# A change to a kernel

A Trainium2 kernel in Tile. Each change is traced through the code before it is run; then its result is given, and at the end why.

## The inputs

From the reference program:

~~~python
kernel_name = 'mk_prb_d1_jaxref_r2_1632b0'
~~~

The reference program's inputs, by name, type and shape:

~~~text
L0_attn_x: float32 [8, 1024, 512]
L0_attn_wq: float32 [512, 16, 32]
L0_attn_wk: float32 [512, 16, 32]
L0_attn_wv: float32 [512, 16, 32]
L0_attn_wo: float32 [512, 512]
L0_attn_omega: float32 [128, 32]
L0_attn_ln1_g: float32 [512]
L0_attn_ln1_b: float32 [512]
L0_attn_w1: float32 [512, 2048]
L0_attn_b1: float32 [2048]
L0_attn_w2: float32 [2048, 512]
L0_attn_b2: float32 [512]
L0_attn_ln2_g: float32 [512]
L0_attn_ln2_b: float32 [512]
L0_ffn_W_r: float32 [512, 512]
L0_ffn_W_k: float32 [512, 512]
L0_ffn_W_v: float32 [512, 512]
L0_ffn_mu_r: float32 [512]
L0_ffn_mu_k: float32 [512]
~~~

## The kernel

This version passes the check below. Lines that stand in the diff are not repeated here, as marked.

~~~python
import math
from contextlib import ExitStack
import concourse.bass as bass
import concourse.tile as tile
from concourse import mybir
from concourse.masks import make_identity
from concourse._compat import with_exitstack
F32 = mybir.dt.float32
F16 = mybir.dt.float16
I32 = mybir.dt.int32
AF = mybir.ActivationFunctionType
ALU = mybir.AluOpType
AX = mybir.AxisListType
PSUM = bass.MemoryType.PSUM
DRAM = bass.MemoryType.DRAM
NB, S, D = 8, 1024, 512
H, HK, M = 16, 32, 128
# ... lines 18 to 23 stand in the diff
SV = 16.0
SU = 16.0
SG = 16.0
SKA = 4.0
KSC = 32.0 ** -0.25
EPSP = 0.375
LNA = math.log(EPSP / (1e-6 * 128.0 ** 0.5))
# ... lines 31 to 36 stand in the diff
    nc = tc.nc
    const = ctx.enter_context(tc.tile_pool(name="const", bufs=1))
    dram = ctx.enter_context(tc.tile_pool(name="dram", bufs=1, space=DRAM))
    ident = const.tile([128, 128], F32)
    make_identity(nc, ident)
    ident16 = const.tile([128, 128], F16)
    nc.vector.tensor_copy(ident16, ident)
    xn_d = [dram.tile([128, D], F32, name=f"xnd{i}") for i in range(NB * 8)]
    at_d = [dram.tile([128, D], F32, name=f"atd{i}") for i in range(NB * 8)]
    ff_d = [dram.tile([128, D], F32, name=f"ffd{i}") for i in range(NB * 8)]
    def split_w(pool, dst_h, dst_l, src, scale=SW, tag="e"):
        st = pool.tile([128, 512], F32, name="wst", tag=tag, bufs=4 if tag == "e" else 3)
# ... lines 49 to 55 stand in the diff
        mv = sm([128, n, 2], "mv")
        for i, t in enumerate(ts):
            st = pool.tile([128, 6], F32, name="bst" + tag, tag="bst" + tag)
            nc.vector.bn_stats(st, t)
            nc.vector.bn_aggr(mv[:, i, :], st)
        v = sm([128, n], "va")
        nc.vector.tensor_scalar(v, mv[:, :, 1], eps, None, ALU.add)
        y = sm([128, n], "rs")
        yi = y.bitcast(I32)
# ... lines 65 to 86 stand in the diff
        nc.gpsimd.memset(ones16, 1.0)
        o3 = sp.tile([96, 128], F32, tag="e", bufs=4, name="o3")
        nc.sync.dma_start(out=o3, in_=om3)
        omf = sp.tile([96, 128], F16, tag="e", bufs=4, name="omf")
        nc.scalar.activation(omf, o3, AF.Copy, scale=SU)
        oml = sp.tile([96, 128], F16, tag="e", bufs=4, name="oml")
        nc.vector.scalar_tensor_tensor(oml, o3, SU, omf, ALU.mult, ALU.subtract)
        oms = wp.tile([99, 128], F16)
        nc.gpsimd.memset(oms[96:99, :], -SU * SU)
        nc.vector.tensor_copy(oms[0:64, :], omf[0:64, :])
        nc.vector.tensor_copy(oms[64:96, :], oml[64:96, :])
        ee = wp.tile([96, 32], F16)
        nc.vector.memset(ee[64:96, :], 0.0)
        nc.vector.tensor_copy(ee[0:32, :], ident16[0:32, 0:32])
        nc.vector.tensor_copy(ee[32:64, :], ident16[32:64, 32:64])
        mur = wp.tile([128, 4], F32)
        nc.sync.dma_start(out=mur, in_=mu_r)
        muk = wp.tile([128, 4], F32)
        nc.sync.dma_start(out=muk, in_=mu_k)
        W = {}
# ... lines 107 to 118 stand in the diff
        kst = {}
        qst = {}
        kvp = {}
        kvz = {}
        ots = {}
        def L(b, j):
# ... lines 125 to 158 stand in the diff
                for a, w in ((0, 0), (0, 1), (1, 0)):
                    nc.tensor.matmul(
                        ps, sel_s(stat[a], c), sel_m(mov[w], c), start=(n == 0), stop=(n == 11)
                    )
# ... lines 163 to 174 stand in the diff
            nc.vector.scalar_tensor_tensor(v[:, :, 33:65], p3, sc, v[:, :, 0:32], ALU.mult, ALU.subtract)
        def proj_a(kind, b, u):
            blk, g = divmod(u, NG)
# ... lines 178 to 190 stand in the diff
            ud = stk[kind, b, u]
            sk = st([99, 4, BLK], F16, "sk" + kind, 3 if kind == "q" else 2)
            for r, z in ((0, 0), (32, 1), (64, 0)):
                nc.sync.dma_start(
                    out=sk[r:r + 32, :, :], in_=ud[:, z, :].rearrange("(j k) t -> k j t", j=4)
                )
            stk[kind, b, u] = sk
        def half_sq(kind, sk):
            ub = ptr.tile([128, 4, 4, 32], F32, name="ub", tag="tr")
            for t in range(4):
                for h in range(4):
                    nc.tensor.matmul(
                        ub[:, t, h, :], sk[0:96, h, t * 128:(t + 1) * 128], ee, start=True, stop=True
                    )
            sqs = st([128, 16, 32], F32, "e", 4)
            nc.scalar.activation(sqs, ub.rearrange("p t h k -> p (t h) k"), AF.Square, scale=1.0 / SU)
            sq = st([128, 16], F32, "sq")
            nc.vector.tensor_reduce(sq, sqs, AX.X, ALU.add)
            return sq
        def proj_tok(sk, t):
            pj = ppj.tile([128, 4, 128], F32, name="pj", tag="pj")
            for h in range(4):
                nc.tensor.matmul(
                    pj[:, h, :], sk[0:96, h, t * 128:(t + 1) * 128], oms[0:96, :], start=True, stop=True
                )
            return pj
        def KB(b, u):
            sk = stk["k", b, u]
            sq = half_sq("k", sk)
            nsq = st([128, 16], F32, "nsq", 1)
# ... lines 221 to 226 stand in the diff
                bi = st([128, 4], F32, "bik", 4)
                nc.vector.scalar_tensor_tensor(
                    bi, mx, -1.0 / (SU * SU), nsq[:, t * 4:t * 4 + 4], ALU.mult, ALU.add
                )
                e = st([128, 4, 128], F32, "e", 4)
                for h in range(4):
                    nc.scalar.activation(
                        e[:, h, :], pj[:, h, :], AF.Exp, bias=bi[:, h:h + 1], scale=1.0 / (SU * SU)
                    )
                nc.vector.tensor_scalar(e, e, EPSP, None, ALU.add)
                eh = st([128, 4, 128], F16, "ekh", 4)
                if t < KH_ACT:
                    nc.scalar.copy(eh, e)
                else:
                    nc.vector.tensor_copy(eh, e)
                el = st([128, 4, 128], F16, "ekl", 4)
                nc.gpsimd.tensor_tensor(el, e, eh, ALU.subtract)
                kst[b, u].append((eh, el))
        def KC(b, u):
# ... lines 246 to 251 stand in the diff
                    hh = g * 4 + h
                    nc.tensor.matmul(
                        ac[:, h, :], eh[:, h, :], v[:, hh, :], start=(t == 0 and h == 0), stop=False,
                        skip_group_check=True,
                    )
                    nc.tensor.matmul(
                        ac[:, h, 0:33], el[:, h, :], v[:, hh, 0:33], start=False,
                        stop=(t == 3 and h == 3), skip_group_check=True,
                    )
            if blk == 0:
                kp = st([128, 4, 65], F32, f"kvp{g}", 1)
                nc.vector.tensor_copy(kp, ac)
                kvp[b, g] = kp
            else:
                kp = kvp[b, g]
                kt = st([128, 4, 65], F32, "kvt", 1)
                nc.vector.tensor_tensor(kt, kp, ac, ALU.add)
                nc.gpsimd.tensor_tensor(kt[:, :, 0:32], kt[:, :, 0:32], kt[:, :, 33:65], ALU.add)
                z = st([128, 4, 66], F16, f"kvz{g}", 1)
                nc.vector.tensor_scalar(z[:, :, 0:33], kt[:, :, 0:33], SKV, None, ALU.mult)
                kr = st([128, 4, 33], F32, "kvr", 1)
                nc.vector.scalar_tensor_tensor(
# ... lines 274 to 279 stand in the diff
                nc.scalar.activation(ep, sm[:, :, 33:66], AF.Copy, scale=EPSP / L11)
                nc.vector.scalar_tensor_tensor(ep, sm[:, :, 0:33], EPSP, ep, ALU.mult, ALU.add)
                kvz[b, g] = (z, ep)
        def QB(b, u):
            sk = stk["q", b, u]
# ... lines 285 to 290 stand in the diff
            nc.vector.tensor_scalar(c0, mx, 1.0 / (SU * SU), None, ALU.mult)
            c1 = st([128, 4, 4], F32, "c1", 1)
            nc.vector.scalar_tensor_tensor(
                c1, sq.rearrange("p (t h) -> p t h", t=4), 0.5, c0, ALU.mult, ALU.add
            )
            cc = st([128, 4, 3, 4], F16, "cc")
            nc.vector.tensor_copy(cc[:, :, 0, :], c1)
            c2 = st([128, 4, 4], F32, "c2", 1)
# ... lines 299 to 304 stand in the diff
            ct = st([12, BLK], F16, "ct", 1)
            nc.scalar.copy(ct, tp.rearrange("p t k -> p (t k)"))
            cd = dram.tile([12, BLK], F16, name="cd", tag="cd", bufs=4)
            nc.sync.dma_start(out=cd, in_=ct)
            nc.sync.dma_start(out=sk[96:99, :, :], in_=cd.rearrange("(a h) t -> a h t", h=4))
        def QC(b, u):
# ... lines 311 to 317 stand in the diff
                eh = st([128, BLK], F16, "eqh", 6)
                if h < QH_ACT:
                    nc.scalar.copy(eh, e)
                else:
                    nc.vector.tensor_copy(eh, e)
                el = st([128, BLK], F16, "eql", 6)
                nc.gpsimd.tensor_tensor(el, e, eh, ALU.subtract)
                r.append((eh, el))
            qst[b, u] = r
# ... lines 327 to 334 stand in the diff
                    eh, el = qst[b, u][h]
                    nc.tensor.matmul(
                        ac[:, h, :], eh[:, tt], z[:, h, :], start=True, stop=False, skip_group_check=True
                    )
                    nc.tensor.matmul(
                        ac[:, h, 0:33], el[:, tt], z[:, h, 0:33], start=False, stop=True,
                        skip_group_check=True,
                    )
                nm = st([128, 4, 33], F32, "nm", 2)
                nc.vector.scalar_tensor_tensor(nm, ac[:, :, 33:66], 1.0 / L11, ep, ALU.mult, ALU.add)
# ... lines 345 to 374 stand in the diff
        mixd = {}
        kact = {}
# ... lines 377 to 388 stand in the diff
                nc.gpsimd.tensor_tensor(df, xs[:, 1:HB + 1], xs[:, 0:HB], ALU.subtract)
                for nm, mu in (("k", muk), ("r", mur)):
                    xm = st([128, HB], F32, "xm", 2)
                    nc.vector.scalar_tensor_tensor(xm, df, mu[:, c:c + 1], xs[:, 0:HB], ALU.mult, ALU.add)
                    mh, ml = res[nm]
                    nc.scalar.copy(mh[:, c, :], xm)
                    nc.vector.tensor_tensor(ml[:, c, :], xm, mh[:, c, :], ALU.subtract)
            mixd[b, hb] = res
# ... lines 397 to 402 stand in the diff
                    mm3(ps[:, e, :], W["fk"], mixd[b, hb]["k"], lambda t, c: t[:, c, ds], lambda t, c: t[:, c, :])
                kr = st([128, 2, HB], F32, "kr", 1)
                nc.scalar.activation(kr, ps, AF.Relu, scale=SKA ** 0.5 / (SX * SW))
                nc.gpsimd.tensor_tensor(kr, kr, kr, ALU.mult)
                ks = slice(d2 * 2, d2 * 2 + 2)
                nc.scalar.copy(kh[:, ks, :], kr)
                nc.vector.tensor_tensor(kl[:, ks, :], kr, kh[:, ks, :], ALU.subtract)
        def ffn_r(b, j):
            hb, t = divmod(j, 2)
            ps = pmm.tile([128, 512], F32, name="psr", tag="mm")
            tt = slice(t * 128, (t + 1) * 128)
            mm3(ps, mixd[b, hb]["r"], W["fr"], lambda a, c: a[:, c, tt], lambda a, c: a[:, c, :])
            r = st([128, 512], F32, "rsg", 2)
            nc.scalar.activation(r, ps, AF.Tanh, scale=0.5 / (SX * SW))
            rr[b, j] = r
        def ffn_o(b, j):
            hb, t = divmod(j, 2)
            ps = pmm.tile([128, 512], F32, name="psf", tag="mm")
            tt = slice(t * 128, (t + 1) * 128)
            mm3(ps, kact[b, hb], W["fv"], lambda a, c: a[:, c, tt], lambda a, c: a[:, c, :])
            r = rr[b, j]
# ... lines 424 to 498 stand in the diff
                for a, w in ((0, 0), (0, 1), (1, 0)):
                    nc.tensor.matmul(
                        ps, sel_s(stat[a], c), sel_m(mov[w], c), start=(n == 0), stop=(n == 11)
# ... lines 502 to 536 stand in the diff
            gh = st([128, BLK], F16, "gh", 3)
            nc.vector.tensor_scalar(gh, g, SG, None, ALU.mult)
            gl = st([128, BLK], F16, "gl", 3)
            nc.vector.scalar_tensor_tensor(gl, g, SG, gh, ALU.mult, ALU.subtract)
            gel[n, fc] = (gh, gl)
        def mlp2(n, fc):
# ... lines 543 to 549 stand in the diff
                nc.tensor.matmul(a, gh[:, tt], w2l[:, fc, :], start=False, stop=False)
                nc.tensor.matmul(a, gl[:, tt], w2h[:, fc, :], start=False, stop=(fc == 15))
        def fin(n):
            ys = [x1s[n][t][0] for t in range(4)]
            for t in range(4):
                nc.vector.scalar_tensor_tensor(
                    ys[t], accs[n, t], 1.0 / (SG * SW), ys[t], ALU.mult, ALU.add
                )
            for t, (mean, rs) in enumerate(ln_stats(sp, ys, 1e-6, "F")):
                i = n * 4 + t
# ... lines 560 to 568 stand in the diff
                nc.vector.tensor_tensor(y, y, xi, ALU.add)
                nc.sync.dma_start(out=out[i * 128:(i + 1) * 128, :], in_=y)
        for t in range(4):
            pre(0, t)
        for n in range(NBK):
            for fc in range(17):
                if fc < 16:
                    mlp1(n, fc)
                if fc >= 1:
                    mlp2(n, fc - 1)
                if 6 <= fc < 10 and n + 1 < NBK:
                    pre(n + 1, fc - 6)
            fin(n)
_INS = [
    "x", "wq", "wk", "wv", "wo", "om3", "ln1_g", "ln1_b", "w1", "b1", "w2", "b2",
    "ln2_g", "ln2_b", "wr", "wkk", "wvv", "mu_r", "mu_k",
]
def kernel(**inputs):
    import numpy as np
    import concourse.bacc as bacc
    from concourse.bass_utils import run_bass_kernel_spmd
    a = {k: np.asarray(v) for k, v in inputs.items()}
    A = lambda n: a["L0_attn_" + n]
    Fn = lambda n: a["L0_ffn_" + n]
    data = {
        "x": A("x").reshape(NB * S, D),
        "wq": A("wq").reshape(D, D),
        "wk": A("wk").reshape(D, D),
        "wv": A("wv").reshape(D, D),
        "wo": A("wo"),
        "om3": np.concatenate([A("omega").T] * 3, axis=0),
        "ln1_g": A("ln1_g"),
        "ln1_b": A("ln1_b"),
        "w1": A("w1"),
        "b1": A("b1").reshape(16, 128).T,
        "w2": A("w2"),
        "b2": A("b2"),
        "ln2_g": A("ln2_g"),
        "ln2_b": A("ln2_b"),
        "wr": Fn("W_r").T,
        "wkk": Fn("W_k").T,
        "wvv": Fn("W_v").T,
        "mu_r": Fn("mu_r").reshape(4, 128).T,
        "mu_k": Fn("mu_k").reshape(4, 128).T,
    }
    nc = bacc.Bacc("TRN2", target_bir_lowering=False, num_devices=1)
    arrays, args = {}, []
    for name in _INS:
        v = np.ascontiguousarray(data[name])
        arrays[f"in_{name}"] = v
        args.append(
# ... lines 620 to 626 stand in the diff
~~~

## The check

Each version is built for the chip and then run in the instruction-level simulator with its race detector on. The run must end, and the outputs must be finite and agree with the reference within bounds. A version can fail by a data race, a semaphore race, a deadlock, NaN or inf, wrong values, a read of memory that it has not written, or a refusal by the build. The simulator fills memory that was never written with NaN and refuses most reads of bytes that still belong to an earlier tile. Tile gives a tile its slot at its first write; tiles of one tag take their slots in the order in which the code first writes them, while other ready work may be reordered; a deadlock over slots is found when the kernel is built.

## Change 1, to the kernel above

~~~diff
--- before.py
+++ after.py
@@ -18,6 +18,7 @@
 FF = 2048
 NG = 4
 BLK = 512
+XO = 16
 NBK = NB * S // BLK
 SX = 4.0
 SW = 256.0
@@ -31,6 +32,23 @@
 SKV = 2.0 ** -2 / (2.0 ** 15 * SV)
 L11 = 2.0 ** 11
 KH_ACT, QH_ACT = 2, 4
+EARLY = {
+    "v", "skk", "ekh", "ekl", "kvp0", "kvp1", "kvp2", "kvp3", "kvt", "kvr", "xt", "mxk", "bik", "nsq",
+}
+LOW = {"xb", "mhk", "mlk", "mhr", "mlr", "kh", "kl", "rsg", "xs", "df", "xm", "kr", "skq"}
+FD0, FDEF = 56, 8
+LANES = {
+    "L": (0.0, 0.2),
+    "big": (0.0, 0.13),
+    "QB": (0.0, 0.1),
+    "KB": (0.06, 0.17),
+    "QC": (0.5, 0.13),
+    "KC": (0.04, 0.17),
+    "QD": (0.02, 0.17),
+    "QE": (0.5, 0.2),
+    "pl": (0.9, 0.02),
+    "mix": (0.03, 0.17),
+}
 @with_exitstack
 def block_kernel(ctx, tc, x, wq, wk, wv, wo, om3, ln1_g, ln1_b, w1, b1, w2, b2,
                  ln2_g, ln2_b, wr, wkk, wvv, mu_r, mu_k, out):
@@ -49,7 +67,7 @@
         nc.sync.dma_start(out=st, in_=src)
         nc.scalar.activation(dst_h, st, AF.Copy, scale=scale)
         nc.vector.scalar_tensor_tensor(dst_l, st, scale, dst_h, ALU.mult, ALU.subtract)
-    def ln_stats(pool, ts, eps, tag):
+    def ln_stats(pool, ts, eps, tag, scale=1.0):
         n = len(ts)
         def sm(shape, nm, dt=F32):
             return pool.tile(shape, dt, name=nm + tag, tag=nm + tag)
@@ -65,22 +83,50 @@
         nc.vector.tensor_scalar(yi, v.bitcast(I32), 1, None, ALU.logical_shift_right)
         nc.vector.tensor_scalar(yi, yi, -1, 0x5F3759DF, ALU.mult, ALU.add)
         w = sm([128, n], "nw")
-        for _ in range(3):
+        for f in (1.0, 1.0, scale):
             nc.vector.tensor_tensor(w, v, y, ALU.mult)
             nc.vector.tensor_tensor(w, w, y, ALU.mult)
-            nc.vector.tensor_scalar(w, w, -0.5, 1.5, ALU.mult, ALU.add)
+            nc.vector.tensor_scalar(w, w, -0.5 * f, 1.5 * f, ALU.mult, ALU.add)
             nc.vector.tensor_tensor(y, y, w, ALU.mult)
         return [(mv[:, i, 0:1], y[:, i:i + 1]) for i in range(n)]
+    bctx = ctx.enter_context(ExitStack())
+    def load_mlp(pool, w1h, w1l, w2h, w2l):
+        def stage():
+            return pool.tile([128, 512], F32, name="wst", tag="wst", bufs=3)
+        for q in range(4):
+            for c in range(4):
+                stg = stage()
+                nc.sync.dma_start(out=stg, in_=w1[c * 128:(c + 1) * 128, q * 512:(q + 1) * 512])
+                s4 = stg.rearrange("p (f k) -> p f k", f=4)
+                qs = slice(q * 4, q * 4 + 4)
+                nc.scalar.activation(w1h[:, qs, c, :], s4, AF.Copy, scale=SW)
+                nc.vector.scalar_tensor_tensor(
+                    w1l[:, qs, c, :], s4, SW, w1h[:, qs, c, :], ALU.mult, ALU.subtract
+                )
+                yield
+            for fc in range(q * 4, q * 4 + 4):
+                stg = stage()
+                nc.sync.dma_start(out=stg, in_=w2[fc * 128:(fc + 1) * 128, :])
+                nc.scalar.activation(w2h[:, fc, :], stg, AF.Copy, scale=SW)
+                nc.vector.scalar_tensor_tensor(
+                    w2l[:, fc, :], stg, SW, w2h[:, fc, :], ALU.mult, ALU.subtract
+                )
+                yield
     with ExitStack() as actx:
+        early = ExitStack()
+        wL = actx.enter_context(tc.tile_pool(name="wL", bufs=1))
+        spL = actx.enter_context(tc.tile_pool(name="spL", bufs=2))
         wp = actx.enter_context(tc.tile_pool(name="wA", bufs=1))
         sp = actx.enter_context(tc.tile_pool(name="spA", bufs=2))
+        wE = early.enter_context(tc.tile_pool(name="wE", bufs=1, side="right"))
+        spE = early.enter_context(tc.tile_pool(name="spE", bufs=2, side="right"))
+        ptr = actx.enter_context(tc.tile_pool(name="ptr", bufs=2, space=PSUM))
+        ppj = actx.enter_context(tc.tile_pool(name="ppj", bufs=3, space=PSUM))
+        pac = actx.enter_context(tc.tile_pool(name="pac", bufs=1, space=PSUM))
         pmm = actx.enter_context(tc.tile_pool(name="pmm", bufs=2, space=PSUM))
-        ptr = actx.enter_context(tc.tile_pool(name="ptr", bufs=2, space=PSUM))
-        ppj = actx.enter_context(tc.tile_pool(name="ppj", bufs=2, space=PSUM))
-        pac = actx.enter_context(tc.tile_pool(name="pac", bufs=1, space=PSUM))
-        ppt = actx.enter_context(tc.tile_pool(name="ppt", bufs=1, space=PSUM))
         def st(shape, dt, name, bufs=2):
-            return sp.tile(shape, dt, name=name, tag=name, bufs=bufs)
+            pool = spE if name in EARLY else spL if name in LOW else sp
+            return pool.tile(shape, dt, name=name, tag=name, bufs=bufs)
         b15 = wp.tile([128, 1], F32)
         nc.gpsimd.memset(b15, LNA)
         ones16 = wp.tile([128, 128], F16)
@@ -107,12 +153,14 @@
         for nm, src in (
             ("v", wv), ("k", wk), ("q", wq), ("fk", wkk), ("fr", wr), ("fv", wvv), ("o", wo)
         ):
-            wh = wp.tile([128, 4, 512], F16, name="wh" + nm)
-            wl = wp.tile([128, 4, 512], F16, name="wl" + nm)
+            pool = wE if nm in "vkq" else wp if nm == "o" else wL
+            wh = pool.tile([128, 4, 512], F16, name="wh" + nm)
+            wl = pool.tile([128, 4, 512], F16, name="wl" + nm)
             for c in range(4):
                 split_w(sp, wh[:, c, :], wl[:, c, :], src[c * 128:(c + 1) * 128, :])
             W[nm] = (wh, wl)
         xblk = {}
+        xbt = {}
         xst = {}
         vt = {}
         stk = {}
@@ -125,34 +173,34 @@
             blk = j // 4
             i = b * 8 + j
             if j % 4 == 0:
-                xp = (
-                    st([128, 4, BLK + 1], F16, "xh", 2),
-                    st([128, 4, BLK + 1], F16, "xl", 2),
-                )
-                for z in range(2):
-                    if blk == 0:
-                        nc.gpsimd.memset(xp[z][:, :, 0:1], 0.0)
-                    else:
-                        nc.gpsimd.tensor_copy(xp[z][:, :, 0:1], xblk[b, blk - 1][z][:, :, BLK:BLK + 1])
-                xblk[b, blk] = xp
+                xb = st([128, 2, 4, XO + BLK], F16, "xb", 2)
+                if blk == 0:
+                    nc.gpsimd.memset(xb[:, :, :, XO - 1:XO], 0.0)
+                else:
+                    nc.gpsimd.tensor_copy(
+                        xb[:, :, :, XO - 1:XO], xbt[b, blk - 1][:, :, :, XO + BLK - 1:XO + BLK]
+                    )
+                xbt[b, blk] = xb
+                xblk[b, blk] = (xb[:, 0], xb[:, 1])
+            xb = xbt[b, blk]
             if j % 2 == 0:
                 ts = []
                 for k in range(2):
-                    xt = st([128, D], F32, "xt", 3)
+                    xt = st([128, D], F32, "xt", 4)
                     nc.sync.dma_start(out=xt, in_=x[(i + k) * 128:(i + k + 1) * 128, :])
                     ts.append(xt)
-                xst[b, j // 2] = list(zip(ts, ln_stats(sp, ts, 1e-5, "L")))
-            xh, xl = xblk[b, blk]
-            tt = slice((j % 4) * 128 + 1, (j % 4) * 128 + 129)
+                xst[b, j // 2] = list(zip(ts, ln_stats(spE, ts, 1e-5, "L", SX)))
+            tt = slice((j % 4) * 128 + XO, (j % 4) * 128 + XO + 128)
             xt, (mean, rs) = xst[b, j // 2][j % 2]
-            xn = st([128, D], F32, "xn")
+            xn = xt
             nc.vector.tensor_scalar(xn, xt, mean, rs, ALU.subtract, ALU.mult)
             nc.sync.dma_start(out=xn_d[i], in_=xn)
-            tp = ptr.tile([128, 4, 128], F32, name="tpx", tag="tr")
-            for c in range(4):
-                nc.tensor.transpose(tp[:, c, :], xn[:, c * 128:(c + 1) * 128], ident)
-            nc.scalar.activation(xh[:, :, tt], tp, AF.Copy, scale=SX)
-            nc.vector.scalar_tensor_tensor(xl[:, :, tt], tp, SX, xh[:, :, tt], ALU.mult, ALU.subtract)
+            hl = st([128, 2, D], F16, "u2", 3)
+            nc.scalar.copy(hl[:, 0, :], xn)
+            nc.gpsimd.tensor_tensor(hl[:, 1, :], xn, hl[:, 0, :], ALU.subtract)
+            nc.sync.dma_start(
+                out=xb[:, :, :, tt], in_=hl.rearrange("p z (c k) -> p (z c) k", c=4), transpose=True
+            )
         def mm3(ps, stat, mov, sel_s, sel_m):
             n = 0
             for c in range(4):
@@ -163,12 +211,12 @@
                     n += 1
         def V(b, j):
             xp = xblk[b, j // 4]
-            tt = slice((j % 4) * 128 + 1, (j % 4) * 128 + 129)
+            tt = slice((j % 4) * 128 + XO, (j % 4) * 128 + XO + 128)
             ps = pmm.tile([128, 512], F32, name="psv", tag="mm")
             mm3(ps, xp, W["v"], lambda t, c: t[:, c, tt], lambda t, c: t[:, c, :])
             v = st([128, H, 65], F16, "v", 8)
             vt[b, j] = v
-            nc.gpsimd.memset(v[:, :, 32:33], SV)
+            nc.gpsimd.memset(v[:, :, 32:33], 1.0)
             p3 = ps.rearrange("p (h k) -> p h k", h=H)
             sc = SV / (SX * SW)
             nc.scalar.activation(v[:, :, 0:32], p3, AF.Copy, scale=sc)
@@ -178,13 +226,13 @@
             ps = pmm.tile([128, 512], F32, name="psu", tag="mm")
             gs = slice(g * 128, (g + 1) * 128)
             mm3(
-                ps, W[kind], xblk[b, blk], lambda t, c: t[:, c, gs], lambda t, c: t[:, c, 1:BLK + 1]
+                ps, W[kind], xblk[b, blk], lambda t, c: t[:, c, gs], lambda t, c: t[:, c, XO:XO + BLK]
             )
             sc = KSC * SU / (SX * SW)
             u2 = st([128, 2, BLK], F16, "u2", 3)
             nc.scalar.activation(u2[:, 0, :], ps, AF.Copy, scale=sc)
             nc.vector.scalar_tensor_tensor(u2[:, 1, :], ps, sc, u2[:, 0, :], ALU.mult, ALU.subtract)
-            ud = dram.tile([128, 2, BLK], F16, name="ud", tag="ud" + kind, bufs=6)
+            ud = dram.tile([128, 2, BLK], F16, name="ud", tag="ud" + kind, bufs=8)
             nc.sync.dma_start(out=ud, in_=u2)
             stk[kind, b, u] = ud
         def proj_l(kind, b, u):
@@ -221,6 +269,7 @@
             nc.vector.tensor_scalar(nsq, sq, -0.5, LNA, ALU.mult, ALU.add)
             kst[b, u] = []
             for t in range(4):
+                yield
                 pj = proj_tok(sk, t)
                 mx = st([128, 4], F32, "mxk", 4)
                 nc.vector.tensor_reduce(mx, pj, AX.X, ALU.max)
@@ -246,6 +295,8 @@
             blk, g = divmod(u, NG)
             ac = pac.tile([128, 4, 65], F32, name="ackv", tag="ac")
             for t in range(4):
+                if t:
+                    yield
                 eh, el = kst[b, u][t]
                 v = vt[b, blk * 4 + t]
                 for h in range(4):
@@ -274,6 +325,11 @@
                     kr, kt[:, :, 0:33], SKV, z[:, :, 0:33], ALU.mult, ALU.subtract
                 )
                 nc.vector.tensor_scalar(z[:, :, 33:66], kr, L11, None, ALU.mult)
+                kvz[b, g] = z
+        def KD(b, u):
+            blk, g = divmod(u, NG)
+            if blk == 1:
+                z = kvz[b, g]
                 sm = pac.tile([128, 4, 66], F32, name="acs", tag="ac")
                 nc.tensor.matmul(sm, ones16, z, start=True, stop=True)
                 ep = st([128, 4, 33], F32, f"eps{g}", 1)
@@ -285,6 +341,7 @@
             sq = half_sq("q", sk)
             mx = st([128, 4, 4], F32, "mxq")
             for t in range(4):
+                yield
                 pj = proj_tok(sk, t)
                 nc.vector.tensor_reduce(mx[:, t, :], pj, AX.X, ALU.max)
             c0 = st([128, 4, 4], F32, "c0", 1)
@@ -299,6 +356,7 @@
             nc.vector.tensor_tensor(c2, c1, cc[:, :, 0, :], ALU.subtract)
             nc.vector.tensor_copy(cc[:, :, 1, :], c2)
             nc.vector.tensor_tensor(cc[:, :, 2, :], c2, cc[:, :, 1, :], ALU.subtract)
+            yield
             tp = ptr.tile([12, 4, 128], F16, name="tpc", tag="tr")
             for t in range(4):
                 nc.tensor.transpose(tp[:, t, :], cc[:, t, :, :].rearrange("p a h -> p (a h)"), ident16)
@@ -311,7 +369,9 @@
             sk = stk["q", b, u]
             r = []
             for h in range(4):
-                pt = ppt.tile([128, BLK], F32, name="pt", tag="pt")
+                if h:
+                    yield
+                pt = ppj.tile([128, BLK], F32, name="pt", tag="pj")
                 nc.tensor.matmul(pt, oms, sk[:, h, :], start=True, stop=True)
                 e = st([128, BLK], F32, "e", 4)
                 nc.scalar.activation(e, pt, AF.Exp, bias=b15, scale=1.0 / (SU * SU))
@@ -327,8 +387,10 @@
         def QD(b, u):
             blk, g = divmod(u, NG)
             z, ep = kvz[b, g]
-            ots[b, u] = []
-            for t in range(4):
+            ot = ots[b, u] = st([128, 4, 128], F32, "ot", 2)
+            for t in range(4):
+                if t:
+                    yield
                 tt = slice(t * 128, (t + 1) * 128)
                 ac = pac.tile([128, 4, 66], F32, name="acn", tag="ac")
                 for h in range(4):
@@ -345,30 +407,27 @@
                 nc.vector.tensor_tensor(nm, ac[:, :, 0:33], nm, ALU.add)
                 rc = st([128, 4], F32, "rc", 3)
                 nc.vector.reciprocal(rc, nm[:, :, 32:33].rearrange("p h o -> p (h o)"))
-                ot = st([128, 128], F32, "ot", 5)
                 nc.gpsimd.tensor_tensor(
-                    ot.rearrange("p (h k) -> p h k", h=4),
+                    ot[:, t, :].rearrange("p (h k) -> p h k", h=4),
                     nm[:, :, 0:32],
                     rc[:, :, None].to_broadcast([128, 4, 32]),
                     ALU.mult,
                 )
-                ots[b, u].append(ot)
         def QE(b, u):
-            tp = ptr.tile([128, 4, 128], F32, name="tpo", tag="tr")
-            for t in range(4):
-                nc.tensor.transpose(tp[:, t, :], ots[b, u][t], ident)
-            oh = st([128, 4, 128], F16, "oh", 6)
-            nc.scalar.activation(oh, tp, AF.Copy, scale=SV)
-            ol = st([128, 4, 128], F16, "ol", 6)
-            nc.vector.scalar_tensor_tensor(ol, tp, SV, oh, ALU.mult, ALU.subtract)
-            ots[b, u] = (oh, ol)
+            ot = ots[b, u]
+            o2 = st([128, 2, 4, 128], F16, "u2", 3)
+            nc.scalar.copy(o2[:, 0], ot)
+            nc.gpsimd.tensor_tensor(o2[:, 1], ot, o2[:, 0], ALU.subtract)
+            oT = st([128, 2, 4, 128], F16, "oT", 7)
+            nc.sync.dma_start(out=oT, in_=o2.rearrange("p z t k -> p (z t) k"), transpose=True)
+            ots[b, u] = (oT[:, 0], oT[:, 1])
         def O(b, j):
             i = b * 8 + j
             blk, t = divmod(j, 4)
             ps = pmm.tile([128, 512], F32, name="pso", tag="mm")
             o4 = [[ots[b, blk * 4 + c][z] for c in range(4)] for z in range(2)]
             mm3(ps, o4, W["o"], lambda a, c: a[c][:, t, :], lambda t, c: t[:, c, :])
-            so = st([128, D], F32, "so", 2)
+            so = st([128, D], F32, "so", 1)
             nc.scalar.activation(so, ps, AF.Copy, scale=1.0 / (SV * SW))
             nc.sync.dma_start(out=at_d[i], in_=so)
         HB = 256
@@ -377,12 +436,14 @@
         rr = {}
         def mix(b, hb):
             blk, o = divmod(hb, 2)
-            o *= HB
+            o = o * HB + XO - 1
             hh, ll = xblk[b, blk]
             res = {}
             for nm in ("k", "r"):
                 res[nm] = (st([128, 4, HB], F16, "mh" + nm, 1), st([128, 4, HB], F16, "ml" + nm, 1))
             for c in range(4):
+                if c:
+                    yield
                 xs = st([128, HB + 1], F32, "xs", 1)
                 nc.gpsimd.tensor_tensor(xs, hh[:, c, o:o + HB + 1], ll[:, c, o:o + HB + 1], ALU.add)
                 df = st([128, HB], F32, "df", 1)
@@ -397,6 +458,8 @@
         def ffn_k(b, hb):
             kh, kl = kact[b, hb] = (st([128, 4, HB], F16, "kh", 1), st([128, 4, HB], F16, "kl", 1))
             for d2 in range(2):
+                if d2:
+                    yield
                 ps = pmm.tile([128, 2, HB], F32, name="psk", tag="mm")
                 for e in range(2):
                     ds = slice((d2 * 2 + e) * 128, (d2 * 2 + e + 1) * 128)
@@ -424,75 +487,82 @@
             nc.vector.scalar_tensor_tensor(r, r, 1.0, ps, ALU.add, ALU.mult)
             nc.sync.dma_start(out=ff_d[b * 8 + j], in_=r)
         NU = NB * 8
-        for n in range(NU + 17):
-            def run(f, lag, *pre):
+        def chain(*fs):
+            for f in fs:
+                r = f()
+                if r is not None:
+                    yield from r
+                yield
+        def slot(n):
+            def at(f, lag, *pre):
                 if 0 <= n - lag < NU:
                     b, u = divmod(n - lag, 8)
-                    f(*pre, b, u)
-            run(L, 0)
-            run(QB, 8)
-            run(KB, 5)
-            run(V, 3)
-            run(proj_a, 4, "k")
-            run(proj_l, 4, "k")
-            run(proj_a, 4, "q")
-            run(proj_l, 7, "q")
-            run(QC, 9)
-            run(KC, 6)
-            run(QD, 10)
-            run(QE, 11)
+                    return [lambda: f(*pre, b, u)]
+                return []
+            def fat(f, lag):
+                k = n - lag
+                if k >= FD0:
+                    k = max(k - FDEF, FD0) if k >= FD0 + FDEF else NU
+                return [lambda: f(*divmod(k, 8))] if 0 <= k < NU else []
+            big = at(V, 2) + at(proj_a, 4, "k") + at(proj_a, 4, "q")
             if n % 2 == 0:
-                run(lambda b, u: mix(b, u // 2), 4)
-                run(lambda b, u: ffn_k(b, u // 2), 4)
-                run(ffn_r, 4)
+                big += fat(lambda b, u: ffn_k(b, u // 2), 4) + fat(ffn_r, 4) + fat(ffn_r, 3)
             else:
-                run(ffn_r, 4)
-                run(lambda b, u: ffn_o(b, u - 1), 4)
-                run(ffn_o, 4)
-            if (n - 14) % 4 == 0:
-                run(O, 14)
-                run(O, 13)
-            if (n - 15) % 4 == 0:
-                run(O, 13)
-                run(O, 12)
-    with ExitStack() as bctx:
-        wp = bctx.enter_context(tc.tile_pool(name="wB", bufs=1))
-        sp = bctx.enter_context(tc.tile_pool(name="spB", bufs=2))
-        pw1 = bctx.enter_context(tc.tile_pool(name="pw1", bufs=2, space=PSUM))
-        pgm = bctx.enter_context(tc.tile_pool(name="pgm", bufs=2, space=PSUM))
-        pacc = bctx.enter_context(tc.tile_pool(name="pacc", bufs=4, space=PSUM))
+                big += fat(lambda b, u: ffn_o(b, u - 1), 4) + fat(ffn_o, 4)
+                big += at(O, 17) + at(O, 16)
+            lanes = [
+                (*LANES["L"], at(L, 0)),
+                (*LANES["big"], big),
+                (*LANES["QB"], at(QB, 10)),
+                (*LANES["KB"], at(KB, 5)),
+                (*LANES["QC"], at(QC, 11)),
+                (*LANES["KC"], at(KC, 6)),
+                (*LANES["QD"], at(KD, 7) + at(QD, 12)),
+                (*LANES["QE"], at(QE, 13)),
+                (*LANES["pl"], at(proj_l, 4, "k") + at(proj_l, 9, "q")),
+            ]
+            if n % 2 == 1:
+                lanes.append((*LANES["mix"], fat(lambda b, u: mix(b, u // 2), 3)))
+            return [[off, k, st, chain(*fs)] for k, (off, st, fs) in enumerate(lanes) if fs]
+        for n in range(NU + 21):
+            if n == NU + 7:
+                early.close()
+                wB = bctx.enter_context(tc.tile_pool(name="wB", bufs=1, side="right"))
+                w1h = wB.tile([128, 16, 4, 128], F16, name="w1h")
+                w1l = wB.tile([128, 16, 4, 128], F16, name="w1l")
+                w2h = wB.tile([128, 16, 512], F16, name="w2h")
+                w2l = wB.tile([128, 16, 512], F16, name="w2l")
+                loads = load_mlp(wB, w1h, w1l, w2h, w2l)
+            if n >= NU + 7:
+                for _ in range(3):
+                    next(loads, None)
+            todo = slot(n)
+            while todo:
+                todo.sort(key=lambda q: q[:2])
+                q = todo[0]
+                try:
+                    next(q[3])
+                    q[0] += q[2]
+                except StopIteration:
+                    todo.pop(0)
+        for _ in loads:
+            pass
+    with ExitStack() as bctx2:
+        sp = bctx2.enter_context(tc.tile_pool(name="spB", bufs=2, reuse_waits="tile"))
+        pw1 = bctx2.enter_context(tc.tile_pool(name="pw1", bufs=2, space=PSUM, reuse_waits="tile"))
         def st(shape, dt, name, bufs=2):
             return sp.tile(shape, dt, name=name, tag=name, bufs=bufs)
         def bvec(src, name):
-            t = wp.tile([128, D], F32, name=name)
+            t = sp.tile([128, D], F32, name=name, tag=name, bufs=1)
             nc.sync.dma_start(out=t, in_=src[None, :].to_broadcast([128, D]))
             return t
-        b1t = wp.tile([128, 16], F32)
+        b1t = sp.tile([128, 16], F32, name="b1t", tag="b1t", bufs=1)
         nc.sync.dma_start(out=b1t, in_=b1)
         g1 = bvec(ln1_g, "g1")
         be1 = bvec(ln1_b, "be1")
         bb2 = bvec(b2, "bb2")
         g2 = bvec(ln2_g, "g2")
         be2 = bvec(ln2_b, "be2")
-        w1h = wp.tile([128, 16, 4, 128], F16, name="w1h")
-        w1l = wp.tile([128, 16, 4, 128], F16, name="w1l")
-        w2h = wp.tile([128, 16, 512], F16, name="w2h")
-        w2l = wp.tile([128, 16, 512], F16, name="w2l")
-        for q in range(4):
-            for c in range(4):
-                f = lambda t: t[:, q * 4:(q + 1) * 4, c, :]
-                stg = sp.tile([128, 4, 128], F32, name="wst", tag="g", bufs=3)
-                nc.sync.dma_start(
-                    out=stg,
-                    in_=w1[c * 128:(c + 1) * 128, q * 512:(q + 1) * 512].rearrange(
-                        "p (f k) -> p f k", f=4
-                    ),
-                )
-                nc.scalar.activation(f(w1h), stg, AF.Copy, scale=SW)
-                nc.vector.scalar_tensor_tensor(f(w1l), stg, SW, f(w1h), ALU.mult, ALU.subtract)
-            for k in range(4):
-                fc = q * 4 + k
-                split_w(sp, w2h[:, fc, :], w2l[:, fc, :], w2[fc * 128:(fc + 1) * 128, :], tag="g")
         def mm3(ps, stat, mov, sel_s, sel_m):
             n = 0
             for c in range(4):
@@ -502,35 +572,37 @@
                     )
                     n += 1
         x1T = {}
+        x1b = {}
         x1s = {}
         def pre(n, t):
             if t == 0:
-                x1T[n] = (st([128, 4, BLK], F16, "x1h"), st([128, 4, BLK], F16, "x1l"))
+                x1b[n] = st([128, 2, 4, BLK], F16, "x1b")
+                x1T[n] = (x1b[n][:, 0], x1b[n][:, 1])
                 ts = []
                 for k in range(4):
                     s = st([128, 512], F32, "x1", 8)
                     nc.sync.dma_start(out=s, in_=at_d[n * 4 + k])
                     xn = st([128, 512], F32, "xnr", 3)
                     nc.sync.dma_start(out=xn, in_=xn_d[n * 4 + k])
-                    nc.gpsimd.tensor_tensor(s, s, xn, ALU.add)
+                    nc.vector.scalar_tensor_tensor(s, xn, 1.0 / SX, s, ALU.mult, ALU.add)
                     ts.append(s)
                 x1s[n] = list(zip(ts, ln_stats(sp, ts, 1e-6, "P")))
-            xh, xl = x1T[n]
             tt = slice(t * 128, (t + 1) * 128)
             x1, (mean, rs) = x1s[n][t]
             nc.vector.tensor_scalar(x1, x1, mean, rs, ALU.subtract, ALU.mult)
             nc.gpsimd.tensor_tensor(x1, x1, g1, ALU.mult)
             nc.gpsimd.tensor_tensor(x1, x1, be1, ALU.add)
-            tp = pgm.tile([128, 4, 128], F32, name="tpp", tag="gm")
-            for c in range(4):
-                nc.tensor.transpose(tp[:, c, :], x1[:, c * 128:(c + 1) * 128], ident)
-            nc.scalar.activation(xh[:, :, tt], tp, AF.Copy, scale=SX)
-            nc.vector.scalar_tensor_tensor(xl[:, :, tt], tp, SX, xh[:, :, tt], ALU.mult, ALU.subtract)
+            hl = st([128, 2, D], F16, "hl", 2)
+            nc.scalar.activation(hl[:, 0, :], x1, AF.Copy, scale=SX)
+            nc.vector.scalar_tensor_tensor(hl[:, 1, :], x1, SX, hl[:, 0, :], ALU.mult, ALU.subtract)
+            nc.sync.dma_start(
+                out=x1b[n][:, :, :, tt], in_=hl.rearrange("p z (c k) -> p (z c) k", c=4), transpose=True
+            )
             nc.gpsimd.tensor_tensor(x1, x1, bb2, ALU.add)
         gel = {}
         accs = {}
         def mlp1(n, fc):
-            ps = pw1.tile([128, BLK], F32, name="psw1", tag="w1")
+            ps = pw1.tile([128, BLK], F32, name="psw1", tag="w1", bufs=4)
             mm3(ps, (w1h, w1l), x1T[n], lambda a, c: a[:, fc, c, :], lambda a, c: a[:, c, :])
             g = st([128, BLK], F32, "g", 3)
             nc.scalar.activation(g, ps, AF.Gelu, scale=1.0 / (SX * SW), bias=b1t[:, fc:fc + 1])
@@ -543,7 +615,7 @@
             gh, gl = gel[n, fc]
             for t in range(4):
                 if fc == 0:
-                    accs[n, t] = pacc.tile([128, 512], F32, name="acc", tag="acc")
+                    accs[n, t] = pw1.tile([128, 512], F32, name="acc", tag="acc", bufs=4)
                 a = accs[n, t]
                 tt = slice(t * 128, (t + 1) * 128)
                 nc.tensor.matmul(a, gh[:, tt], w2h[:, fc, :], start=(fc == 0), stop=False)
@@ -560,9 +632,9 @@
                 y = ys[t]
                 nc.vector.tensor_scalar(y, y, mean, rs, ALU.subtract, ALU.mult)
                 nc.gpsimd.tensor_tensor(y, y, g2, ALU.mult)
-                f = st([128, 512], F32, "f", 3)
+                f = st([128, 512], F32, "f", 2)
                 nc.sync.dma_start(out=f, in_=ff_d[i])
-                xi = st([128, 512], F32, "xi", 3)
+                xi = st([128, 512], F32, "xi", 2)
                 nc.sync.dma_start(out=xi, in_=x[i * 128:(i + 1) * 128, :])
                 nc.gpsimd.tensor_tensor(xi, xi, be2, ALU.add)
                 nc.vector.scalar_tensor_tensor(xi, f, 0.5 / (SKA * SW), xi, ALU.mult, ALU.add)
@@ -620,7 +692,7 @@
             nc.dram_tensor(f"in_{name}", v.shape, mybir.dt.from_np(v.dtype), kind="ExternalInput").ap()
         )
     args.append(nc.dram_tensor("out_0", (NB * S, D), F32, kind="ExternalOutput").ap())
-    with tile.TileContext(nc) as tc:
+    with tile.TileContext(nc, schedule_with_timeline_sim=True) as tc:
         block_kernel(tc, *args)
     r = run_bass_kernel_spmd(nc, [arrays], core_ids=[0])
     return r.results[0]["out_0"].reshape(NB, S, D)
~~~

### Trace

1. Diff in order.
   - Constants: `XO = 16`, `EARLY`/`LOW` name sets, deferral `FD0, FDEF`, lane offsets.
   - `ln_stats`: a factor in the last Newton step.
   - `load_mlp`: generator filling w1h/w1l/w2h/w2l through `wst`, 3 slots.
   - Pools: wL, spL, wA, spA on the left, wE and spE on the right; PSUM is ptr 2, ppj 3, pac 1, pmm 2.
   - `L`: one `xb` tile [128,2,4,528], in-place xn, transposing DMA. `V`: column 32 holds 1.0.
   - `KB`, `KC`, `QB`, `QC`, `QD`, `mix`, `ffn_k` become generators; `KD` is split from `KC`; pt moves to `pj`.
   - `QE` transposes by DMA into `oT`, 7 slots. New lags; `early.close()` at n = 71.
   - Phase B: weights in wB, PSUM tags w1 4 and acc 4, `hl` with DMA transpose.

2. Do the scales still agree? The last pass computes `w*(-0.5*f)+1.5*f` with f = SX = 4, so y is 4 rs, xn is 4 times the normalised row, and `hl` needs no scale. `pre` reads xn_d with `1.0 / SX`. In `V`, columns 0:32 hold 16v while column 32 falls from 16 to 1, so the quotient in `ot` is 16 times the old one; `QE` drops its SV factor, and `O` still divides by SV*SW. The smaller denominator in fp16 z: a sum of at least 1024·0.375 = 384 times SKV = 2^-21 is about 1.8e-4 in total. A partition's share is smaller and may be subnormal, but `kr` times L11 carries the remainder. Scales close.

3. Does the transposing DMA meet its limits? The source is [128, 8, 128] fp16 and the destination `xb[:, :, :, tt]`. A row is 528·2 = 1056 = 33·32 bytes, and tt starts at 32 + 256k bytes, so every block is 32-byte aligned. The dtype has 2 bytes, the destination is SBUF, and 128 partitions is a multiple of 16. The Trainium skill's DMA page warns that two transposing streams corrupt each other silently; all three sites issue from `nc.sync`, one stream. Every block is 128 by 128, giving the k-on-partition order that `t[:, c, tt]` wants.

4. Is the carry column written before it is read? Column 15 is memset for blk 0 and copied from column 527 of the previous `xbt` for blk 1. `mix` starts at o·256+15 and takes 257 columns: hb 0 reads 15..271, from j 0 and 1; hb 1 reads 271..527. It runs at n = 3, 5, 7, 9, after those L calls. Columns 0..14 are never read. Written in time.

5. Reuse of `xb`, two slots: batch 1 blk 0 first writes at n = 8. The last readers of batch 0 blk 0 are proj_a u = 3 at n = 7, V j = 3 at n = 5, mix hb 1 at n = 5 and L's carry copy at n = 4, all earlier in program order. `v` with 8 slots: j = 12 at n = 14 takes j = 4's slot, last read by KC u = 7 at n = 13. `oT` with 7: u = 7 at n = 20 takes u = 0's, last read by O at n = 19. At most six `ud` tiles of one tag are live. All safe.

6. Producers and consumers by lag. KB u at n = u+5, KC u+6, KD u+7: kvz for g = 0 becomes a tuple at n = 11, and QD u = 0 comes at n = 12. QD u = 4 at n = 16 precedes KC of the next batch at n = 18. QB at 10 follows proj_l q at 9, QC is 11, QD 12, QE 13. O at n = 17 reads u = 3, made at n = 16. The deferral maps k = 64..71 to 56..63 and skips 56..63 on first sight; parity is kept because 8 is even, so mix at n = 67 precedes ffn_k at 68 and ffn_o at 69. The last O is at n = 79 of 84. Nothing is read before it exists.

7. Can `pac`, one slot, deadlock? KD writes at 0.02, KC begins its tile at 0.04 and yields at 0.21, 0.38 and 0.55. QD's first tile at 0.19 comes between, and must wait until KC's last matmul and copy release the bank. That is a wait on later-issued code. Does KC t = 1..3 need anything behind QD? It reads ekh/ekl from KB of slot n−1, v, and its own bank; kp, kt and z wait only on earlier slots. KB of n−1 waits on KC of n−1 for ekh, and on `e` tiles. QC h2 of that slot, at 0.76, waits on QD at 0.70, but KB's last `e` at 0.74 precedes it; of that slot's QC tiles, KB's e tiles wait only on those of h0 and h1, whose eqh slots were freed in slot n−2. No path returns to QD, and KC's ready matmuls may pass the blocked one. No cycle, and KC's bank-wide start clear at t = 0 meets no other live group.

8. `early.close()` at n = 71. KC is last at n = 69, KB at 68, L at 63, V at 65, proj_a at 67; KD at 70 touches only z and eps in spA. skq and the FFN tiles sit in LOW on the left. wB then takes the right side, with releases tracked. The 32 load steps fit in 14·3 = 42 pulls.

9. SBUF in bytes.
   - Left: const 768; wL 24576; spL 16896+8192+4096+4096+1056+1024+2048+2048+12288 = 51744; wA about 8864; spA about 54304 (e 8192, eqh and eql 12288, u2 6144, ot 4096, oT 14336, so 2048, z and eps 4352, the rest small). Sum 140256.
   - Right: wE 24576; spE about 47680 (xt 8192, v 16640, skk 8192, ekh and ekl 8192, kvp 4224, small). Sum 72256.
   - Total 212512 against about 208 KiB = 212992. It fits by a few hundred bytes; unprinted small tiles could shift this slightly.
   - wB is 65536+6144 = 71680, within the right side's former extent. Phase B's spB, near 75 KiB, has ample room.

10. PSUM: 2+3+1+2 = 8 banks in phase A, 4+4 = 8 in phase B. GpSimd additions (`hl[:, 1, :]`, `o2[:, 1]`) take SBUF operands only. Phase B's x1b, hl and accs carry ordinary tile dependencies; x1b has two slots for n and n+1. The meaning of `reuse_waits="tile"` is not shown on any printed line.

11. Weighing: the riskiest new accesses are QD's bank taken while KC is suspended, closed by KC's inputs all coming from slot n−1 or earlier, and the SBUF sum, which is tight but inside. No certain fault was found; the forecast is a pass, with space and slot order as the remaining doubt.

Verdict before the run: it passes the check (chance of passing: 82 in 100).

### Result

The version passed the check.

## Why change 1 passed

A near version produced NaN or inf:

~~~text
NonfiniteError: atd3_134 has 65536 nan elements, 100%
~~~

From that version to this one:

~~~diff
--- before.py
+++ after.py
@@ -510,6 +510,5 @@
             else:
                 big += fat(lambda b, u: ffn_o(b, u - 1), 4) + fat(ffn_o, 4)
-                k = (n - 17) % 4
-                big += at(O, 17 + k // 2) + at(O, 16 + k // 2)
+                big += at(O, 17) + at(O, 16)
             lanes = [
                 (*LANES["L"], at(L, 0)),
~~~

The most fragile place shown is which output rows `O` writes. The passing line `big += at(O, 17) + at(O, 16)` sits in the odd-n branch. It runs token tiles n−17 (even) and n−16 (odd), so n = 17, 19, …, 79 covers indices 0 to 63 once each. Every `at_d[i]` is therefore stored by `nc.sync.dma_start(out=at_d[i], in_=so)` before `pre` loads it.

The near version used `k = (n - 17) % 4` and lags `17 + k // 2`, `16 + k // 2`. At n = 17 that gives j = 0, 1. At n = 19, k = 2, so the lags are 18 and 17 and j = 1, 2. At n = 21 and 23 it gives 4, 5 and 5, 6. Tiles 3 and 7 of each batch are never written, while 1 and 5 are written twice.

The message fits: `atd3_134` has 65536 NaN elements, 128·512, the whole tile, and 3 is the first missing index. Its reader is the load `in_=at_d[n * 4 + k]` with n = 0, k = 3.

The deciding rule comes from the code: each tile read must have been written under that index. The NaN fill comes from the check's stated behaviour. What a chip would read in those bytes is not run.

The trace in hindsight. Step 6 comes closest: it dates the first and last `O`, but never checks that n−17 and n−16 together cover all 64 indices, the point on which the near version failed.

Step 2 is false in "about 1.8e-4 in total. A partition's share is smaller and may be subnormal". `KC` contracts over tokens, so each feature partition holds at least 1024·0.375 = 384, and 384·2^-21 ≈ 1.83e-4 per partition, a normal fp16 value.

Step 3's "giving the k-on-partition order" rests on unprinted transpose behaviour. Step 10 admits that of `reuse_waits`. The pass settles both for the simulator, along with step 7's `pac` order and step 9's finding that phase A fits in SBUF, though not the exact number of bytes left over.

Step 9 puts "Phase B's spB, near 75 KiB". The printed tags sum to about 73 KiB: x1b 16384, x1 16384, xnr 6144, hl 4096, g 6144, gh and gl 6144, f and xi 8192, the five vectors 10240, and some 700 bytes of small tiles. The ample room it concludes still stands.

To carry over. When a change regroups pipeline lags under a parity or modulo test, list the indices each stage runs for one full period and check that every stored tile a later phase loads appears exactly once.
